# Sync-queue waits ahead of the quad loads, and the tensor engine's wait for the input weights, in a hand-synchronised attention and mixture-of-experts kernel

A Trainium2 kernel in raw Bass, reviewed for correctness before it was run.

## The reference

~~~python
import numpy as np
import jax
import jax.numpy as jnp
def _softmax(x, axis=-1):
    return jax.nn.softmax(x, axis=axis)
def _gelu(x):
    return jax.nn.gelu(x, approximate=True)
def _silu(x):
    return jax.nn.silu(x)
def _sigmoid(x):
    return jax.nn.sigmoid(x)
def _layernorm(x, axis=-1, eps=1e-05):
    m = jnp.mean(x, axis=axis, keepdims=True)
    v = jnp.var(x, axis=axis, keepdims=True)
    return (x - m) / jnp.sqrt(v + eps)
def _scatter_add(tgt, idx, src, axis=0):
    return tgt.at[idx].add(src)
def _segment_sum(src, seg, n):
    return jax.ops.segment_sum(src, seg, n)
kernel_name = 'mk_prb_d1_jaxref_r2_dfc1ee'
def setup_inputs(seed: int=0):
    np.random.seed(seed)
    _w = jnp.asarray
    def _L0_attn_setup():
        import jax, jax.numpy as jnp
        import numpy as np
        import math
        NUM_RFS = 512
        DIM = 512
        OUT_DIM = 512
        B, S = (4, 1024)
        def _rfs(xw, ab, AB, gs):
            dot_products = jnp.einsum('...d,rd->...r', xw, ab[:, None] * gs)
            correction = (0.5 * jnp.sum(xw * xw, axis=-1))[..., None] * (ab * ab)
            return 1.0 / math.sqrt(NUM_RFS) * AB * jnp.exp(dot_products - correction)
        key = jax.random.key(seed)
        k1, k2, k3, k4 = jax.random.split(key, 4)
        x = jax.random.normal(k1, (B, S, DIM), dtype=jnp.float32) * 0.03
        input_weights = jax.random.normal(k2, (OUT_DIM, DIM), dtype=jnp.float32) * 0.03
        xis = jax.random.uniform(k3, (NUM_RFS,), dtype=jnp.float32) * 0.5
        proj_matrix = jax.random.normal(k4, (NUM_RFS, DIM), dtype=jnp.float32)
        return {'x': x, 'input_weights': input_weights, 'xis': xis, 'proj_matrix': proj_matrix}
    _L0_attn_in = _L0_attn_setup()
    def _L0_ffn_setup():
        import jax, jax.numpy as jnp
        import numpy as np
        B, S, H = (2, 256, 512)
        E, I = (64, 256)
        K = 8
        G, TG = (8, 4)
        SCALE = 2.5
        T = B * S
        CAP = 256
        def _moe_forward(x, router_w, gate_w, up_w, down_w, shared_gate_w, shared_up_w, shared_down_w):
            b, s, h = x.shape
            tokens = x.reshape(-1, h)
            t = tokens.shape[0]
            logits = tokens @ router_w
            scores = jax.nn.sigmoid(logits)
            eg = E // G
            group_scores = scores.reshape(t, G, eg).max(axis=-1)
            _, sel_groups = jax.lax.top_k(group_scores, TG)
            group_mask = jnp.zeros((t, G), bool).at[jnp.arange(t)[:, None], sel_groups].set(True)
            expert_mask = jnp.repeat(group_mask, eg, axis=1)
            masked_scores = jnp.where(expert_mask, scores, 0.0)
            topk_w, topk_idx = jax.lax.top_k(masked_scores, K)
            topk_w = topk_w / jnp.clip(topk_w.sum(-1, keepdims=True), 1e-09)
            topk_w = topk_w * SCALE
            flat_e = topk_idx.reshape(-1)
            onehot = jax.nn.one_hot(flat_e, E, dtype=jnp.int32)
            prior = jnp.cumsum(onehot, axis=0) - onehot
            pos = jnp.take_along_axis(prior, flat_e[:, None], axis=1)[:, 0]
            valid = (pos < CAP).astype(tokens.dtype)
            pos_c = jnp.minimum(pos, CAP - 1)
            tidx = jnp.repeat(jnp.arange(t), K)
            dispatch = jnp.zeros((E, CAP, h), tokens.dtype)
            dispatch = dispatch.at[flat_e, pos_c].add(tokens[tidx] * valid[:, None])
            g = jnp.einsum('ech,ehi->eci', dispatch, gate_w)
            u = jnp.einsum('ech,ehi->eci', dispatch, up_w)
            expert_out = jnp.einsum('eci,eih->ech', jax.nn.silu(g) * u, down_w)
            gathered = expert_out[flat_e, pos_c]
            contrib = gathered * (topk_w.reshape(-1) * valid)[:, None]
            output = jnp.zeros((t, h), tokens.dtype).at[tidx].add(contrib)
            sg = jax.nn.silu(tokens @ shared_gate_w) * (tokens @ shared_up_w)
            output = output + sg @ shared_down_w
            return output.reshape(b, s, h)
        key = jax.random.key(seed)
        ks = jax.random.split(key, 9)
        s_h = 1.0 / np.sqrt(H)
        s_i = 1.0 / np.sqrt(I)
        return {'x': jax.random.normal(ks[0], (B, S, H), jnp.float32), 'router_w': jax.random.normal(ks[1], (H, E), jnp.float32) * s_h, 'gate_w': jax.random.normal(ks[2], (E, H, I), jnp.float32) * s_h, 'up_w': jax.random.normal(ks[3], (E, H, I), jnp.float32) * s_h, 'down_w': jax.random.normal(ks[4], (E, I, H), jnp.float32) * s_i, 'shared_gate_w': jax.random.normal(ks[5], (H, I), jnp.float32) * s_h, 'shared_up_w': jax.random.normal(ks[6], (H, I), jnp.float32) * s_h, 'shared_down_w': jax.random.normal(ks[7], (I, H), jnp.float32) * s_i}
    _L0_ffn_in = _L0_ffn_setup()
    _d = {'L0_attn_x': _L0_attn_in['x'], 'L0_attn_input_weights': _L0_attn_in['input_weights'], 'L0_attn_xis': _L0_attn_in['xis'], 'L0_attn_proj_matrix': _L0_attn_in['proj_matrix'], 'L0_ffn_router_w': _L0_ffn_in['router_w'], 'L0_ffn_gate_w': _L0_ffn_in['gate_w'], 'L0_ffn_up_w': _L0_ffn_in['up_w'], 'L0_ffn_down_w': _L0_ffn_in['down_w'], 'L0_ffn_shared_gate_w': _L0_ffn_in['shared_gate_w'], 'L0_ffn_shared_up_w': _L0_ffn_in['shared_up_w'], 'L0_ffn_shared_down_w': _L0_ffn_in['shared_down_w']}
    _x0 = _d['L0_attn_x']
    _d['L0_attn_x'] = jax.random.normal(jax.random.fold_in(jax.random.key(seed), 1), (4, 2048, 512), dtype=_x0.dtype)
    del _x0
    return _d
def reference(L0_attn_x, L0_attn_input_weights, L0_attn_xis, L0_attn_proj_matrix, L0_ffn_router_w, L0_ffn_gate_w, L0_ffn_up_w, L0_ffn_down_w, L0_ffn_shared_gate_w, L0_ffn_shared_up_w, L0_ffn_shared_down_w):
    def _L0_attn_ref(x, input_weights, xis, proj_matrix):
        import jax, jax.numpy as jnp
        import numpy as np
        import math
        NUM_RFS = 512
        DIM = 512
        OUT_DIM = 512
        B, S = (4, 1024)
        def _rfs(xw, ab, AB, gs):
            dot_products = jnp.einsum('...d,rd->...r', xw, ab[:, None] * gs)
            correction = (0.5 * jnp.sum(xw * xw, axis=-1))[..., None] * (ab * ab)
            return 1.0 / math.sqrt(NUM_RFS) * AB * jnp.exp(dot_products - correction)
        ab = xis
        AB = jnp.exp(xis)
        weights = _rfs(input_weights, ab, AB, proj_matrix)
        feats = _rfs(x, ab, AB, proj_matrix)
        return jnp.einsum('bsr,or->bso', feats, weights)
    def _L0_ffn_ref(x, router_w, gate_w, up_w, down_w, shared_gate_w, shared_up_w, shared_down_w):
        import jax, jax.numpy as jnp
        import numpy as np
        B, S, H = (2, 256, 512)
        E, I = (64, 256)
        K = 8
        G, TG = (8, 4)
        SCALE = 2.5
        T = B * S
        CAP = 256
        def _moe_forward(x, router_w, gate_w, up_w, down_w, shared_gate_w, shared_up_w, shared_down_w):
            b, s, h = x.shape
            tokens = x.reshape(-1, h)
            t = tokens.shape[0]
            logits = tokens @ router_w
            scores = jax.nn.sigmoid(logits)
            eg = E // G
            group_scores = scores.reshape(t, G, eg).max(axis=-1)
            _, sel_groups = jax.lax.top_k(group_scores, TG)
            group_mask = jnp.zeros((t, G), bool).at[jnp.arange(t)[:, None], sel_groups].set(True)
            expert_mask = jnp.repeat(group_mask, eg, axis=1)
            masked_scores = jnp.where(expert_mask, scores, 0.0)
            topk_w, topk_idx = jax.lax.top_k(masked_scores, K)
            topk_w = topk_w / jnp.clip(topk_w.sum(-1, keepdims=True), 1e-09)
            topk_w = topk_w * SCALE
            flat_e = topk_idx.reshape(-1)
            onehot = jax.nn.one_hot(flat_e, E, dtype=jnp.int32)
            prior = jnp.cumsum(onehot, axis=0) - onehot
            pos = jnp.take_along_axis(prior, flat_e[:, None], axis=1)[:, 0]
            valid = (pos < CAP).astype(tokens.dtype)
            pos_c = jnp.minimum(pos, CAP - 1)
            tidx = jnp.repeat(jnp.arange(t), K)
            dispatch = jnp.zeros((E, CAP, h), tokens.dtype)
            dispatch = dispatch.at[flat_e, pos_c].add(tokens[tidx] * valid[:, None])
            g = jnp.einsum('ech,ehi->eci', dispatch, gate_w)
            u = jnp.einsum('ech,ehi->eci', dispatch, up_w)
            expert_out = jnp.einsum('eci,eih->ech', jax.nn.silu(g) * u, down_w)
            gathered = expert_out[flat_e, pos_c]
            contrib = gathered * (topk_w.reshape(-1) * valid)[:, None]
            output = jnp.zeros((t, h), tokens.dtype).at[tidx].add(contrib)
            sg = jax.nn.silu(tokens @ shared_gate_w) * (tokens @ shared_up_w)
            output = output + sg @ shared_down_w
            return output.reshape(b, s, h)
        return _moe_forward(x, router_w, gate_w, up_w, down_w, shared_gate_w, shared_up_w, shared_down_w)
    x = L0_attn_x
    xn = _layernorm(x, axis=-1)
    x = x + _L0_attn_ref(xn, L0_attn_input_weights, L0_attn_xis, L0_attn_proj_matrix) + _L0_ffn_ref(xn, L0_ffn_router_w, L0_ffn_gate_w, L0_ffn_up_w, L0_ffn_down_w, L0_ffn_shared_gate_w, L0_ffn_shared_up_w, L0_ffn_shared_down_w)
    return x
_drawn_inputs = setup_inputs
def setup_inputs(seed=0):
    import zlib
    import numpy as np
    out = dict(_drawn_inputs(seed))
    spreads = {}
    factors = {'L0_ffn_router_w': 2.97,
     'L0_ffn_gate_w': 2.981,
     'L0_ffn_up_w': 2.79,
     'L0_ffn_down_w': 2.794}
    for name, (base, spread) in spreads.items():
        noise = np.random.default_rng([zlib.crc32(name.encode()), seed]).standard_normal(out[name].shape)
        drawn = base * np.exp(spread * noise) if base else spread * noise
        out[name] = jnp.asarray(drawn.astype(out[name].dtype))
    for name, factor in factors.items():
        out[name] = (out[name] * factor).astype(out[name].dtype)
    return out
~~~

## The kernel before

This version failed with a semaphore race:

~~~text
SemaphoreRace: PE (I-2729) waits for semaphore $113 iw_loaded1 >= 16, which can be met by SP (I-56) (incremented it to 16) and also by SP (I-57) (incremented it to 32): on hardware the wait may pass after either.
~~~

Parts that the change does not touch are left out, as marked.

~~~python
from contextlib import ExitStack
import concourse.bass as bass
from concourse import mybir
ALU = mybir.AluOpType
ACT = mybir.ActivationFunctionType
F32 = mybir.dt.float32
F32R = mybir.dt.float32r
BF16 = mybir.dt.bfloat16
I32 = mybir.dt.int32
U32 = mybir.dt.uint32
AX_X = mybir.AxisListType.X
P = 128
H = 512
HB = H // P
TOKENS = 8192
GROUP = 512
J = GROUP // P
GROUPS = TOKENS // GROUP
E = 64
EG = 8
RG = E // EG
TOP_GROUPS = 4
K = 8
CAP = 256
CB = CAP // P
I = 256
IB = I // P
SCALE = 2.5
EPS = 1e-5
RSQRT_SEED = 0x5F3759DF
SLOTS = E * CAP
SPARE = CAP
SQ = 32
XN_STD = 64
XN_QUAD = 16 * (HB + P // SQ)
ROW = H + E
GU = 2 * HB * I
DN = IB * H
BLOCKS = TOKENS // P
CHUNK = 4
CHUNKS = E // CHUNK
E_COLS = [slice(48, 48 + CAP), slice(32, 32 + CAP)]
# ... lines 43 to 53 left out
def four(i, k):
    return Turn(i + k // 2, k % 2, 1 - k // 2)
def at_least(eng, sem, value):
    if not (isinstance(value, int) and value <= 0):
        eng.wait_ge(sem, value)
def build(nc, x, iw, xis, proj, router_w, gate_w, up_w, down_w, sgate_w, sup_w, sdown_w, out):
    with ExitStack() as ctx:
        def sb(name, shape, dt=F32):
            return ctx.enter_context(nc.sbuf_tensor(name, shape, dt))
        def ps(name, shape):
            return ctx.enter_context(nc.psum_tensor(name, shape, F32))
        def sem(name):
            return ctx.enter_context(nc.semaphore(name))
        rows = nc.dram_tensor("rows", [TOKENS + SPARE, ROW], F32).ap()
        counts_d = nc.dram_tensor("counts_d", [E, 1 + BLOCKS, P], BF16).ap()
# ... lines 69 to 186 left out
        proj_loaded = [sem(f"proj_loaded{half}") for half in range(2)]
        iw_loaded = [sem(f"iw_loaded{half}") for half in range(2)]
        router_loaded = sem("router_loaded")
        table_made = sem("table_made")
# ... lines 191 to 200 left out
        router_hi_made = sem("router_hi_made")
        router_made = sem("router_made")
        shared_hi_made = sem("shared_hi_made")
        shared_lo_made = sem("shared_lo_made")
        vec_step = sem("vec_step")
        x_loaded = [sem(f"x_loaded{b}") for b in range(2)]
        moments_made = sem("moments_made")
        xn_made = sem("xn_made")
        norm_made = sem("norm_made")
        xn_stored = sem("xn_stored")
        quad_loaded = sem("quad_loaded")
        quad_turned = sem("quad_turned")
        first_kept = sem("first_kept")
        w_made = sem("w_made")
        w_stored = sem("w_stored")
        turned = sem("turned")
        xt_hi_made = sem("xt_hi_made")
        xt_lo_made = sem("xt_lo_made")
        dot_done = sem("dot_done")
        exp_done = sem("exp_done")
        feat_hi_made = sem("feat_hi_made")
        feat_lo_made = sem("feat_lo_made")
        gate_done = sem("gate_done")
        up_done = sem("up_done")
        tanh_done = sem("tanh_done")
        hid_made = sem("hid_made")
        hid_hi_made = sem("hid_hi_made")
        hid_lo_made = sem("hid_lo_made")
        out_done = sem("out_done")
        residual_loaded = [sem(f"residual_loaded{b}") for b in range(2)]
        out_free = sem("out_free")
        out_stored = [sem(f"out_stored{b}") for b in range(2)]
        logits_done = sem("logits_done")
        logits_t_done = sem("logits_t_done")
        logits_t_made = sem("logits_t_made")
        expn_made = sem("expn_made")
        chosen_made = sem("chosen_made")
        counts_done = sem("counts_done")
        earlier_made = sem("earlier_made")
        counts_made = sem("counts_made")
        counts_stored = [sem(f"counts_stored{b}") for b in range(2)]
        chunk_loaded = sem("chunk_loaded")
        past_made = sem("past_made")
        lookup_done = sem("lookup_done")
        signs_summed = sem("signs_summed")
        token_made = sem("token_made")
        spare_made = sem("spare_made")
        slot_cols_made = sem("slot_cols_made")
        gu_loaded = [sem(f"gu_loaded{b}") for b in range(2)]
        dn_loaded = [sem(f"dn_loaded{b}") for b in range(2)]
        gathered = [sem(f"gathered{b}") for b in range(2)]
        slot_w_made = sem("slot_w_made")
        e_turned = sem("e_turned")
        e_xt_hi_made = sem("e_xt_hi_made")
        e_xt_lo_made = sem("e_xt_lo_made")
        egu_hi_made = sem("egu_hi_made")
        egu_lo_made = sem("egu_lo_made")
        edn_hi_made = sem("edn_hi_made")
        edn_lo_made = sem("edn_lo_made")
        e_gate_done = sem("e_gate_done")
        e_up_done = sem("e_up_done")
        silu_done = sem("silu_done")
        e_hid_made = sem("e_hid_made")
        e_hid_hi_made = sem("e_hid_hi_made")
        e_hid_lo_made = sem("e_hid_lo_made")
        down_done = sem("down_done")
        e_out_made = sem("e_out_made")
        added = sem("added")
        x_groups = x.rearrange("b s h -> (b s) h").rearrange("(g j p) h -> g p j h", j=J, p=P)
        x_halves = x.rearrange("b s h -> (b s) h").rearrange("(g a j p) h -> g a p j h", a=2, j=2, p=P)
        x_quads = x.rearrange("b s h -> (b s) h").rearrange("(g q j t) h -> g q t j h", q=P // SQ, j=J, t=SQ)
        rows_squares = rows[0:TOKENS, :].rearrange("(g k t) h -> g t k h", k=J * P // SQ, t=SQ)
        rows_quads = rows[0:TOKENS, :].rearrange("(g q j t) h -> g q t j h", q=P // SQ, j=J, t=SQ)
        rows_groups = rows[0:TOKENS, :].rearrange("(g j p) h -> g p j h", j=J, p=P)
        out_halves = out[0:TOKENS, :].rearrange("(g a j p) h -> g a p j h", a=2, j=2, p=P)
        counts_groups = counts_d[:, 1:, :].rearrange("e (g q j) t -> g j e q t", q=2, j=2)
        chunks_own = counts_d[:, 1:, :].rearrange("(n c) b t -> n b c t", c=CHUNK)
        chunks_prev = counts_d.rearrange("(n c) b t -> n b c t", c=CHUNK)
        block = ctx.enter_context(nc.Block())
        @block.sync
        def _(sp):
            def load_x(g):
                sp.dma_start(xbuf[g.b][:], x_groups[g.n]).then_inc(x_loaded[g.b], 16)
            def load_x_quads(g):
                for q in range(P // SQ):
                    sp.dma_start(xbuf[g.b][q:P:P // SQ], x_quads[g.n, q]).then_inc(x_loaded[g.b], 16)
            def load_gate_up(b, gate, up):
                sp.dma_start(raw[b][:, 0:GU // 2].rearrange("p (c i) -> p c i", c=HB),
                             gate.rearrange("(c p) i -> p c i", p=P)).then_inc(gu_loaded[b], 16)
                sp.dma_start(raw[b][:, GU // 2:GU].rearrange("p (c i) -> p c i", c=HB),
                             up.rearrange("(c p) i -> p c i", p=P)).then_inc(gu_loaded[b], 16)
            def load_rows(place, source, loaded):
                sp.dma_start(place, source.rearrange("(p c) n -> p c n", p=P)).then_inc(loaded, 16)
            def load_down(b, down):
                sp.dma_start(raw[b][:, GU:], down.rearrange("(p c) h -> p (c h)", p=P)).then_inc(dn_loaded[b], 16)
            def load_shared_down(b):
                sp.dma_start(raw[b][:, GU:].rearrange("p (c h) -> p c h", c=IB),
                             sdown_w.rearrange("(c p) h -> p c h", p=P)).then_inc(dn_loaded[b], 16)
            def store_xn(g):
                sp.wait_ge(xn_made, g.n + 1)
                sp.dma_start(rows_groups[g.n][:, :, 1:H], xn[:, :, 1:]).then_inc(xn_stored, 16)
                sp.wait_ge(first_kept, g.n + 1)
                sp.dma_start(rows_groups[g.n][:, :, 0:1], xn_first[:].unsqueeze(2),
                             allow_slow_non_contiguous=True).then_inc(xn_stored, 16)
            def load_quad(g):
                sp.wait_ge(xn_made, g.n + 1)
                sp.wait_ge(norm_made, g.n + 1)
                at_least(sp, quad_turned, 2 * (g.n - 2))
                sp.wait_ge(xn_stored, XN_STD + XN_QUAD * (g.n - 2))
                for b in range(HB):
                    sp.dma_start(quad[b * SQ:(b + 1) * SQ, :], xn_quarters[:, b]).then_inc(quad_loaded, 16)
            def store_xn_quads(g):
                sp.wait_ge(quad_loaded, 16 * HB * (g.n - 1))
                for b in range(HB):
                    at = slice(1 if b == 0 else 0, P)
                    sp.dma_start(rows_squares[g.n][:, :, b * P + at.start:(b + 1) * P],
                                 quad[b * SQ:(b + 1) * SQ, :].rearrange("p (k c) -> p k c", c=P)[:, :, at]).then_inc(
                        xn_stored, 16)
                for q in range(P // SQ):
                    sp.dma_start(rows_quads[g.n, q][:, :, 0:1], xn_first[q:P:P // SQ].unsqueeze(2),
                                 allow_slow_non_contiguous=True).then_inc(xn_stored, 16)
            def store_w(g):
                sp.wait_ge(w_made, g.n + 1)
                sp.dma_start(rows_groups[g.n][:, :, H:ROW], weight[:]).then_inc(w_stored, 16)
            def store_counts(g):
                sp.wait_ge(counts_made, g.n + 1)
                for j in range(2):
                    sp.dma_start(counts_groups[g.n, j], counts[g.b][j * E:(j + 1) * E]).then_inc(
                        counts_stored[g.b], 16)
            def load_chunk(n):
                at_least(sp, past_made, n)
                sp.dma_start(counts_own[:], chunks_own[n]).then_inc(chunk_loaded, 16)
                sp.dma_start(counts_prev[:], chunks_prev[n]).then_inc(chunk_loaded, 16)
            def load_residual(g):
                for a in range(2):
                    at_least(sp, out_stored[a], 16 * g.n)
                    sp.dma_start(outs[a][:], x_halves[g.n, a]).then_inc(residual_loaded[a], 16)
            def store_out(g, a):
                sp.wait_ge(out_free, 2 + J * g.n + 2 * a + 2)
                sp.dma_start(out_halves[g.n, a], outs[a][:]).then_inc(out_stored[a], 16)
            def group(g, first=False):
                nxt, later = g.next(), Turn(g.i + 1, g.b)
                if first:
                    store_xn(nxt)
                else:
                    load_x_quads(later)
                load_residual(g)
                store_out(g, 0)
                store_w(nxt)
                store_counts(nxt)
                load_quad(later)
                store_out(g, 1)
                store_xn_quads(later)
            def before_last_group(g):
                nxt = g.next()
                load_residual(g)
                sp.wait_ge(quad_turned, 2 * (GROUPS - 2))
                load_gate_up(1, gate_w[1], up_w[1])
                load_down(1, down_w[1])
                sp.wait_ge(xt_lo_made, 2 * (GROUPS + 2))
                load_gate_up(0, gate_w[0], up_w[0])
                load_down(0, down_w[0])
                store_out(g, 0)
                store_w(nxt)
                store_counts(nxt)
                store_out(g, 1)
            sp.dma_start(xis_row[:], xis.rearrange("(c p) -> c p", p=P)).then_inc(xis_loaded, 16)
            for source, place, loaded in ((proj, xbuf[1], proj_loaded), (iw, iw_raw, iw_loaded)):
                for half in range(2):
                    at = slice(1 if half == 0 and source is iw else half * H // 2, (half + 1) * H // 2)
                    sp.dma_start(place[:, :, at], source.rearrange("(c p) d -> p c d", p=P)[:, :, at]).then_inc(
                        loaded[half], 16)
            sp.dma_start(iw_raw[:, :, H:], iw.rearrange("(c p) d -> p c d", p=P)[:, :, 0:1],
                         allow_slow_non_contiguous=True).then_inc(iw_loaded[1], 16)
            load_x(turn(0))
            load_rows(router_raw, router_w, router_loaded)
            sp.dma_start(router_first, router_w[0:1, :].to_broadcast([P, E])).then_inc(router_loaded, 16)
            load_rows(shared_raw[:, 0], sgate_w, shared_loaded)
            load_rows(shared_raw[:, 1], sup_w, shared_loaded)
            for m, source in enumerate((sgate_w, sup_w)):
                sp.dma_start(shared_first[:, m], source[0:1, :].to_broadcast([P, I])).then_inc(
                    shared_loaded, 16)
            load_shared_down(0)
            sp.wait_ge(consts_made, 1)
            sp.dma_start(counts_d[:, 0, :], no_count[:]).then_inc(table_made, 16)
            for c in range(SPARE // P):
                at = slice(TOKENS + c * P, TOKENS + (c + 1) * P)
                sp.dma_start(rows[at, :], zeros).then_inc(table_made, 16)
                sp.dma_start(out[at, :], zeros[:, 0:H]).then_inc(table_made, 16)
            sp.wait_ge(turned, 2)
            load_x(turn(1))
            sp.wait_ge(iw_sums_turned, 1)
            store_xn(turn(0))
            load_x_quads(turn(2))
            sp.wait_ge(table_made, 16 * (1 + 2 * SPARE // P))
            store_w(turn(0))
            store_counts(turn(0))
            sp.wait_ge(shared_less_made, 1)
            sp.wait_ge(router_less_made, 1)
            group(turn(0), first=True)
            group(turn(1))
            with sp.Fori(1, GROUPS // 2 - 1) as i:
                for b in range(2):
                    group(Turn(i, b))
            before_last_group(turn(GROUPS - 2))
            load_residual(turn(GROUPS - 1))
            for b in range(2):
                sp.wait_ge(counts_stored[b], 32 * GROUPS // 2)
            load_chunk(0)
            load_chunk(1)
            store_out(turn(GROUPS - 1), 0)
            sp.wait_ge(egu_lo_made, 1)
            load_gate_up(0, gate_w[2], up_w[2])
            load_chunk(2)
# ... lines 415 to 434 left out
        def _(act):
            copy = ACT.Copy
            def features(s, r, hi, scale=None):
                act.wait_ge(dot_done, HB * s + r + 1)
                at_least(act, feat_lo_made, HB * s + r - 1)
                act.activation(feat[:, r % 2], pmm[r % 2], ACT.Exp, scale=ab[:, r:r + 1]).then_inc(exp_done, 1)
                act.wait_ge(exp_done, HB * s + r + 1)
# ... lines 442 to 445 left out
            def hidden(g, i):
                act.wait_ge(gate_done, IB * g.n + i + 1)
                at_least(act, hid_made, IB * g.n + i)
                act.activation(gate_t[:], pmm[0], ACT.Tanh, scale=0.5).then_inc(tanh_done, 1)
            def hidden_hi(g, i):
                act.wait_ge(hid_made, IB * g.n + i + 1)
                act.activation(shid_hi[:, i, :], hid[:], copy).then_inc(hid_hi_made, 1)
            def copy_logits(g):
                act.wait_ge(logits_t_done, g.n + 1)
                at_least(act, chosen_made, g.n)
                act.activation(logits_t, plog[:], copy).then_inc(logits_t_made, 1)
            def exp_logits(g):
# ... lines 458 to 463 left out
            def hi_quad(g, half):
                act.wait_ge(quad_turned, 2 * (g.n - 2) + half + 1)
                act.wait_ge(up_done, IB * (g.n - 1))
                at = slice(2 * half, 2 * half + 2)
# ... lines 468 to 514 left out
            for half in range(2):
                act.wait_ge(iw_loaded[half], 16 * (half + 1))
            for r in range(HB):
                square_sum(r)
# ... lines 519 to 554 left out
            def e_silu(e):
                act.wait_ge(e_gate_done, e.n + 1)
                at_least(act, e_hid_made, e.n)
                act.activation(gate_t[:], pmm[0], ACT.Silu).then_inc(silu_done, 1)
            def e_hidden_hi(e):
# ... lines 560 to 562 left out
            def e_out(e):
                act.wait_ge(slot_w_made, e.n + 1)
                at_least(act, added, 16 * CB * (e.n - 1))
                for c in range(CB):
                    act.wait_ge(down_done, CB * e.n + c + 1)
# ... lines 568 to 598 left out
        def _(dve):
# ... lines 600 to 620 left out
            def turn_quad(g, half):
                dve.wait_ge(quad_loaded, 16 * HB * (g.n - 1))
                at_least(dve, xt_hi_made, 2 * (g.n - 1 + 2) + 2)
                at = slice(2 * half, 2 * half + 2)
                dve.transpose(xt_whole[:, at, :].rearrange("p c (k i) -> p c k i", i=SQ),
                              quad_blocks[:, at]).then_inc(quad_turned, 1)
            def lo_quad(g, half):
                dve.wait_ge(xt_hi_made, 2 * (g.n + 2) + half + 1)
# ... lines 629 to 662 left out
            def normalise(g, base):
                if isinstance(g.n, int) and g.n <= 2:
                    dve.wait_ge(turned, 2 * (g.n + 2))
                    at_least(dve, xn_stored, 32 * g.n)
                else:
                    dve.wait_ge(quad_loaded, 16 * HB * (g.n - 2))
                    dve.wait_ge(xn_stored, XN_STD + XN_QUAD * (g.n - 2))
                std = isinstance(g.n, int) and g.n < 2
                first = xn[:, :, 0] if std else xn_quarters[:, 0, :, 0]
                for j in range(J):
# ... lines 673 to 675 left out
                    else:
                        ins = dve.tensor_scalar(xn_quarters[:, :, j], xbuf[g.b][:, j, :].rearrange(
                            "p (b c) -> p b c", b=HB), mean_var[:, j, 0:1], rstd[:, j:j + 1], ALU.subtract, ALU.mult)
                ins.then_inc(xn_made, 1)
                step(dve.tensor_tensor(rstd2[:], rstd[:], rstd[:], ALU.mult), base)
                dve.wait_ge(xn_made, g.n + 1)
                dve.tensor_copy(xn_first[:], first).then_inc(first_kept, 1)
                dve.wait_ge(first_kept, g.n + 1)
# ... lines 684 to 713 left out
            def weigh(g, base):
                step(dve.tensor_reduce(wsum[:], top[:], AX_X, ALU.add), base)
                step(dve.tensor_scalar(wsum[:], wsum[:], 1e-9, None, ALU.max), base)
                step(dve.reciprocal(wsum[:], wsum[:]), base)
                at_least(dve, w_stored, 16 * g.n)
                step(dve.scalar_tensor_tensor(out=weight[:], in0=taken[:], scalar=0.0, in1=masked[:],
                                              op0=ALU.is_lt, op1=ALU.mult), base)
# ... lines 721 to 723 left out
            def count(g):
                at_least(dve, counts_stored[g.b], 32 * g.i)
                dve.wait_ge(counts_done, g.n + 1)
                dve.tensor_scalar(counts[g.b][:].rearrange("p q t -> p (q t)"), ppos[:, 0:2 * P], float(CAP), None,
                                  ALU.min).then_inc(counts_made, 1)
            def pass_blocks(n):
                dve.wait_ge(chunk_loaded, 32 * (n + 1))
                at_least(dve, lookup_done, 2 * n)
                dve.tensor_tensor(jump[0:BLOCKS, :, 0:P - 1], counts_own[:, :, 0:P - 1],
                                  counts_prev[0:BLOCKS, :, 0:P - 1], ALU.subtract)
# ... lines 734 to 750 left out
            def hidden(g, i, base):
# ... lines 752 to 754 left out
                dve.wait_ge(up_done, IB * g.n + i + 1)
                at_least(dve, hid_hi_made, IB * g.n + i)
                dve.scalar_tensor_tensor(out=hid[:], in0=gate_a[:], scalar=0.5, in1=pmm[1],
                                         op0=ALU.mult, op1=ALU.mult).then_inc(hid_made, 1)
# ... lines 759 to 845 left out
            for half in range(2):
                dve.wait_ge(iw_loaded[half], 16 * (half + 1))
            step(dve.tensor_reduce(iw_sums[:, 1], iw_raw[:, :, 1:], AX_X, ALU.add))
            dve.wait_ge(iw_norm_made, HB - 1)
# ... lines 850 to 912 left out
            def slot_weights(e):
                at_least(dve, e_out_made, CB * (e.n - 3))
                dve.tensor_copy(slot_w[e.q][:].unsqueeze(2), xe[e.b][:, :, bass.ds(H + e.n, 1)]).then_inc(
                    slot_w_made, 1)
# ... lines 917 to 921 left out
            def e_hidden(e):
                dve.wait_ge(silu_done, e.n + 1)
                dve.wait_ge(e_up_done, e.n + 1)
                at_least(dve, e_hid_hi_made, e.n)
                at_least(dve, e_hid_lo_made, e.n)
                dve.tensor_tensor(hid[:], gate_t[:], pmm[1], ALU.mult).then_inc(e_hid_made, 1)
            def e_hidden_lo(e):
# ... lines 929 to 954 left out
        def _(pe):
# ... lines 956 to 961 left out
            def turn_half(n, src, half, psum=ptr, free=None):
                at_least(pe, xt_lo_made, 2 * n + half if free is None else free)
                for h in range(2):
                    for j in range(J):
# ... lines 966 to 980 left out
            def dense_dots(g, blocks=range(HB)):
                pe.wait_ge(xt_lo_made, 2 * (g.n + 2) + 2)
                for r in blocks:
                    if r < 2:
                        at_least(pe, hid_made, IB * g.n)
                    pe.wait_ge(exp_done, HB * (g.n + 1) + r - 1)
                    projected(r, xt_hi[g.b], xt_lo[g.b], final=True).then_inc(dot_done, 1)
# ... lines 988 to 995 left out
                at = [slice(m * HB * I + h * I + i * P, m * HB * I + h * I + (i + 1) * P) for h in range(HB)]
                ins = products(pmm[m], [(sgu_hi[:, at[h]], sgu_lo[:, at[h]], xt_hi[g.b][:, h, :],
                                         xt_lo[g.b][:, h, :]) for h in blocks],
                               first=0 in blocks, final=final)
                if final:
                    ins.then_inc((gate_done, up_done)[m], 1)
            def logits(g):
                pe.wait_ge(xt_lo_made, 2 * (g.n + 2) + 2)
                at_least(pe, expn_made, g.n)
                for h in range(HB):
                    for part in (xt_hi, xt_lo):
                        ins = pe.matmul(plog[:], router[:, h, :], part[g.b][:, h, :],
                                        start=(h == 0 and part is xt_hi),
                                        stop=(h == HB - 1 and part is xt_lo))
                ins.then_inc(logits_t_done, 1)
            def fold_logits(g):
                pe.wait_ge(logits_t_made, g.n + 1)
                for j in range(J):
                    ins = pe.matmul(plog[:, j * E:(j + 1) * E], logits_t[:, j * P:(j + 1) * P], fold[:],
                                    start=True, stop=True)
                ins.then_inc(logits_done, 1)
            def count(g):
                pe.wait_ge(earlier_made, J * g.n + J)
                at_least(pe, counts_made, g.n)
                for q in range(2):
                    at = ppos[:, q * P:(q + 1) * P]
                    pe.matmul(at, chosen[:, 2 * q:2 * q + 2, :], upto[:], start=True, stop=False)
                    ins = pe.matmul(at, earlier[g.b][:, 2 * q:2 * q + 2, :], ones[:], start=False, stop=True)
                ins.then_inc(counts_done, 1)
            def look_up(n):
                pe.wait_ge(past_made, n + 1)
                at_least(pe, slot_cols_made, n)
                for q in range(2):
                    for e in range(2):
                        for c in range(CB):
                            ins = pe.matmul(plook[q][:, e, c, :], past[:, 2 * q + e, c * P:(c + 1) * P],
                                            jump[:, 2 * q + e, :], start=True, stop=True)
                    ins.then_inc(lookup_done, 1)
            def attention(g, j):
                at = slice(j * P, (j + 1) * P)
                pe.wait_ge(feat_lo_made, HB * (g.n + 2))
                pe.wait_ge(out_free, J * g.n + j + 1)
                products(pout[j % 2], [(feat_hi[:, r, at], feat_lo[:, r, at], wt_hi[:, r, :], wt_lo[:, r, :])
                                          for r in range(HB)], final=False)
            def shared_down(g, j):
                at = slice(j * P, (j + 1) * P)
                pe.wait_ge(hid_lo_made, IB * (g.n + 1))
                products(pout[j % 2], [(shid_hi[:, i, at], shid_lo[:, i, at], sdn_hi[:, i * H:(i + 1) * H],
                                           sdn_lo[:, i * H:(i + 1) * H]) for i in range(IB)],
                         first=False).then_inc(out_done, 1)
            def output(g, j):
                attention(g, j)
                shared_down(g, j)
            def group(g):
                nxt = g.next()
                first = isinstance(g.n, int) and g.n == 0
                dense_dots(g, range(1 if first else 0, HB))
                if first:
                    pe.wait_ge(xn_made, nxt.n + 1)
                    pe.wait_ge(norm_made, nxt.n + 1)
                    turn_half(nxt.n + 2, xn, 0)
                    pe.wait_ge(shared_lo_made, 1)
                shared_products(g, 0, 0)
                if first:
                    turn_half(nxt.n + 2, xn, 1)
                    count(g)
                shared_products(g, 0, 1)
                logits(nxt)
                shared_products(g, 1, 0, (0, 1))
                fold_logits(nxt)
                shared_products(g, 1, 0, (2, 3))
                shared_products(g, 1, 1)
                attention(g, 0)
                attention(g, 1)
                if first:
                    pe.wait_ge(shared_lo_made, 2)
                shared_down(g, 0)
                shared_down(g, 1)
                count(nxt)
                output(g, 2)
                output(g, 3)
            def last_group(g):
                dense_dots(g)
                for m in range(2):
                    shared_products(g, 0, m)
                pe.wait_ge(expn_made, GROUPS)
                look_up(0)
                attention(g, 0)
                for m in range(2):
                    shared_products(g, 1, m)
                attention(g, 1)
                shared_down(g, 0)
                shared_down(g, 1)
                look_up(1)
                output(g, 2)
                attention(g, 3)
            pe.wait_ge(ident_made, 1)
            pe.wait_ge(xis_loaded, 16)
            pe.transpose(ppos[:, 0:HB], xis_row[:], ident[0:HB, 0:HB]).then_inc(xis_turned, 1)
            pe.wait_ge(proj_copied, 2)
            turn_half(0, xn, 0, free=0)
            turn_half(0, xn, 1, psum=pmm2, free=0)
            pe.wait_ge(less_made, 1)
            turn_six(less3).then_inc(less_turned, 1)
            for half in range(2):
                pe.wait_ge(iw_loaded[half], 16)
            pe.wait_ge(pads_made, 1)
            turn_half(1, iw_raw, 0, psum=pout2, free=0)
            turn_half(1, iw_raw, 1, free=1)
            pe.wait_ge(xt_lo_made, 3)
            projected(0, xt_hi[1], xt_lo[1], (0, 1))
            pe.wait_ge(xt_lo_made, 4)
            projected(0, xt_hi[1], xt_lo[1], (2, 3))
            pe.wait_ge(iw_sums_made, 1)
            pe.wait_ge(less_row_made, 1)
            turn_six(iw_sums3).then_inc(iw_sums_turned, 1)
            projected(1, xt_hi[1], xt_lo[1])
            pe.wait_ge(iw_row_made, 1)
            for r in range(2):
                iw_correction(r)
            for r in range(2, HB):
                pe.wait_ge(exp_done, r - 1)
                if r == HB - 1:
                    pe.wait_ge(xn_made, 1)
                    pe.wait_ge(norm_made, 1)
                    turn_half(2, xn, 0, psum=pout2, free=3)
                    turn_half(2, xn, 1, free=4)
                projected(r, xt_hi[1], xt_lo[1])
                iw_correction(r)
            pe.wait_ge(router_made, 1)
            logits(turn(0))
            dense_dots(turn(0), (0,))
            pe.wait_ge(consts_made, 1)
            fold_logits(turn(0))
            group(turn(0))
            group(turn(1))
            with pe.Fori(1, GROUPS // 2 - 1) as i:
                for b in range(2):
                    group(Turn(i, b))
            group(turn(GROUPS - 2))
            last_group(turn(GROUPS - 1))
            def e_turn(e):
                pe.wait_ge(gathered[e.b], 16 * CB * (e.i + 1))
                at_least(pe, e_xt_lo_made, e.n)
                for h in range(HB):
                    for c in range(CB):
                        ins = pe.transpose(ptr_e[:, h, c * P:(c + 1) * P], xe[e.b][:, c, h * P:(h + 1) * P],
                                           ident[:])
                ins.then_inc(e_turned, 1)
            def e_gate_up(e, parts=(0, 1)):
                pe.wait_ge(e_xt_lo_made, e.n + 1)
                pe.wait_ge(egu_lo_made, e.n + 1)
                at_least(pe, e_hid_made, e.n)
                for m in parts:
                    for i in range(IB):
                        at = [slice(m * HB * I + h * I + i * P, m * HB * I + h * I + (i + 1) * P)
                              for h in range(HB)]
                        ins = products(pmm[m][:, i * CAP:(i + 1) * CAP], [
                            (egu_hi[e.b][:, at[h]], egu_lo[e.b][:, at[h]], xt_hi[e.b][:, h, E_COLS[e.b]],
                             xt_lo[e.b][:, h, E_COLS[e.b]]) for h in range(HB)])
                    ins.then_inc((e_gate_done, e_up_done)[m], 1)
            def e_down(e):
                pe.wait_ge(e_hid_lo_made, e.n + 1)
                pe.wait_ge(edn_lo_made, e.n + 1)
                for c in range(CB):
                    at_least(pe, e_out_made, CB * (e.n - 1) + c + 1)
                    at = slice(c * P, (c + 1) * P)
                    products(pout[c], [
                        (hid_hi[:, e.b, i, at], hid_lo[:, e.b, i, at], edn_hi[e.b][:, i * H:(i + 1) * H],
                         edn_lo[e.b][:, i * H:(i + 1) * H]) for i in range(IB)]).then_inc(down_done, 1)
            e_turn(turn(0))
            shared_down(turn(GROUPS - 1), 3)
            e_gate_up(turn(0), (0,))
            e_turn(turn(1))
            e_gate_up(turn(0), (1,))
            pe.wait_ge(out_free, 2 + J * GROUPS)
            e_turn(turn(2))
            e_gate_up(turn(1))
            e_down(turn(0))
            with pe.Fori(0, CHUNKS - 2) as m:
                for k in range(CHUNK):
                    e = four(2 * m + 1, k)
                    e_turn(e.next())
                    e_gate_up(e)
                    if k == 1:
                        look_up(m + 2)
                    e_down(e.prev())
            for n in range(E - 6, E - 1):
                e_turn(turn(n + 1))
                e_gate_up(turn(n))
                e_down(turn(n - 1))
            e_gate_up(turn(E - 1))
            e_down(turn(E - 2))
            e_down(turn(E - 1))
        @block.gpsimd
        def _(pool):
            steps = [0]
            def step(ins):
                ins.then_inc(pool_step, 1)
                steps[0] += 1
            def wait_apart(sem, value, sink=pool_sink):
                pool.wait_ge(sem, value)
                pool.tensor_tensor(sink[:], pool_carrier[:], pool_carrier[:], ALU.add)
            step(pool.memset(ident[:], 0.0))
            pool.wait_ge(pool_step, steps[0])
            pool.affine_select(out=ident[:], in_=ident[:], compare_op=ALU.not_equal, fill=1.0, base=0,
                               pattern=[[-1, P]], channel_multiplier=1).then_inc(ident_made, 1)
            step(pool.memset(pool_carrier[:], 0.0))
            step(pool.memset(upto[:], 1.0))
            step(pool.memset(ones[:], 1.0))
            step(pool.memset(lower[:], 1.0))
# ... lines 1207 to 1238 left out
            with pool.Fori(0, GROUPS // 2) as i:
                for b in range(2):
                    g = Turn(i, b)
                    pool.wait_ge(chosen_made, g.n + 1)
                    for j in range(J):
                        at_least(pool, earlier_made, J * g.n + j)
                        after = earlier[b][:, j + 1, :] if j < J - 1 else earlier[1 - b][:, 0, :]
                        pool.tensor_tensor(after, earlier[b][:, j, :], chosen[:, j, :], ALU.add).then_inc(
# ... lines 1247 to 1254 left out
            def add_rows(e):
                at_least(pool, added, 16 * CB * e.n)
                for c in range(CB):
                    at = CB * e.n + c
# ... lines 1259 to 1263 left out
            pool.wait_ge(slot_cols_made, 1)
            pool.wait_ge(xn_stored, XN_STD + XN_QUAD * (GROUPS - 2))
            pool.wait_ge(w_stored, 16 * GROUPS)
            for n in range(E):
# ... lines 1268 to 1280 left out
_INS = ['L0_attn_x', 'L0_attn_input_weights', 'L0_attn_xis', 'L0_attn_proj_matrix', 'L0_ffn_router_w',
        'L0_ffn_gate_w', 'L0_ffn_up_w', 'L0_ffn_down_w', 'L0_ffn_shared_gate_w', 'L0_ffn_shared_up_w',
        'L0_ffn_shared_down_w']
def kernel(**inputs):
# ... lines 1285 to 1290 left out
    for name in _INS:
        a = _np.ascontiguousarray(inputs[name])
        arrays[f"in_{name}_dram"] = a
        args.append(nc.dram_tensor(f"in_{name}_dram", a.shape, _mybir.dt.from_np(a.dtype), kind="ExternalInput").ap())
    args.append(nc.dram_tensor("out_0_dram", (TOKENS + SPARE, H), _mybir.dt.from_np(_np.dtype("float32")),
# ... lines 1296 to 1300 left out
~~~

## The change

The tensor engine now waits for the full count of each input-weight semaphore before it transposes `iw_raw`. The second half has two loads on its semaphore, so its wait becomes 32, as on the scalar and vector engines. In `load_quad` the sync engine keeps only the wait on `norm_made`. The vector engine reaches that increment only after the conditions of the other three waits hold, or the sync engine has already passed a wait that implies them, so each group costs the queue fewer instructions.

~~~diff
--- before.py
+++ after.py
@@ -302,12 +302,9 @@
                 sp.wait_ge(first_kept, g.n + 1)
                 sp.dma_start(rows_groups[g.n][:, :, 0:1], xn_first[:].unsqueeze(2),
                              allow_slow_non_contiguous=True).then_inc(xn_stored, 16)
             def load_quad(g):
-                sp.wait_ge(xn_made, g.n + 1)
                 sp.wait_ge(norm_made, g.n + 1)
-                at_least(sp, quad_turned, 2 * (g.n - 2))
-                sp.wait_ge(xn_stored, XN_STD + XN_QUAD * (g.n - 2))
                 for b in range(HB):
                     sp.dma_start(quad[b * SQ:(b + 1) * SQ, :], xn_quarters[:, b]).then_inc(quad_loaded, 16)
             def store_xn_quads(g):
                 sp.wait_ge(quad_loaded, 16 * HB * (g.n - 1))
@@ -1097,9 +1094,9 @@
             turn_half(0, xn, 1, psum=pmm2, free=0)
             pe.wait_ge(less_made, 1)
             turn_six(less3).then_inc(less_turned, 1)
             for half in range(2):
-                pe.wait_ge(iw_loaded[half], 16)
+                pe.wait_ge(iw_loaded[half], 16 * (half + 1))
             pe.wait_ge(pads_made, 1)
             turn_half(1, iw_raw, 0, psum=pout2, free=0)
             turn_half(1, iw_raw, 1, free=1)
             pe.wait_ge(xt_lo_made, 3)
~~~

## The check

The check is the build for the chip, then a run in the instruction-level simulator with its race detector on. The run must end, and the outputs must be finite and agree with the reference within bounds. The ways it can end:

A. it passes
B. a data race: two accesses to the same memory (SBUF, PSUM or DRAM) that nothing orders, a PSUM bank conflict among them
C. a semaphore race: a wait that different increments can meet, or an increment or clear that is not ordered with a wait and can change what the wait sees
D. deadlock or hang: instructions wait on each other for ever, whether the build finds the cycle, the simulator stops, or the run times out
E. NaN or inf turns up in an output or on the way
F. wrong values: finite, but they differ from the reference by more than the check allows
G. a read of memory that was never written or still holds another tile's data, or an access out of bounds
H. the build refuses the kernel: no space, an operand or instruction that the hardware rules do not allow, or a check of the builder such as low-precision accumulation
I. the chip stops the program with an error

## The review, before the run

**Input-weight wait.** `iw_loaded[0]` receives one DMA (16). `iw_loaded[1]` receives its half plus `iw_raw[:, :, H:]` (32). The PE wait `16 * (half + 1)` asks for exactly 16 and 32, so no partial count can satisfy it. ScalarE and VectorE already use the same values. SP issues all three loads before its first wait, so the larger count cannot deadlock. The reported race is closed.

**`load_quad`, the `xn_made` wait.** The DMA reads `xn_quarters`. In `normalise`, DVE runs `dve.wait_ge(xn_made, g.n + 1)`, copies `xn_first`, then waits on `first_kept`. The norm goes over column 0, so its write must follow that copy. The increment itself is in omitted lines, but `norm_made >= g.n + 1` then implies `xn_made >= g.n + 1`.

**`load_quad`, the `xn_stored` wait.** The load overwrites `quad`, which the DMAs of `store_xn_quads(g-1)` read.
- For n > 2, `normalise(g)` waits for `XN_STD + XN_QUAD * (g.n - 2)`, the very value removed.
- For n = 2, the first branch waits for `32 * g.n` = 64, which equals `XN_STD`.
- Per group the count is 16·(4+4) = 128 = `XN_QUAD`, so every store is included.

The order passes through DVE to `norm_made` and on to SP.

**`load_quad`, the `quad_turned` wait.** DVE's `turn_quad(g-1)` must have finished reading `quad`. In SP's `group(g)` the load is for g+2 and needs `quad_turned >= 2g`.
- Just before it, `store_counts(nxt)` waits for `counts_made >= g+2`.
- That needs PE `count(nxt)`, which follows `logits(nxt)` and its wait `xt_lo_made >= 2g+8`.
- `lo_quad(g+1, 1)` waits for `xt_hi_made`. ACT's `hi_quad` waits for `quad_turned >= 2(g-1)+2 = 2g`.

The bound is therefore implied, also at the first load of the loop. For group 2 the old bound was 0.

**Semaphore counts after the removal.**
- `quad_loaded` rises by 64 per group. `load_quad(g+1)` is issued after `norm_made` for g+1, and `normalise(g+1)` had waited for all 64 of group g. Two groups' loads never share the count in flight.
- `xn_stored` for group g is raised only after `load_quad(g)`, so after the DVE wait that uses the previous total.
- The DVE increments of `norm_made` come in program order.

**What relied on the old waits.**
- `load_x_quads(g+2)` overwrites `xbuf[g.b]`. `norm_made` from `load_quad(g)` orders it after `normalise(g)`. For group 1 the wait in `store_xn` does this.
- `store_xn_quads` reads `xn_first`, kept before `norm_made`.
- Fewer waits cannot add a deadlock.

**Other visible counts.** `table_made` gets 5 DMAs and is waited at 80. `counts_stored`, `chunk_loaded` and `gathered` are waited at full totals. `added` is serialised by `add_rows`.

**Least trust.** `before_last_group` waits for `quad_turned` 28 before `load_gate_up(1, ...)`, which suggests that `raw[1]` shares bytes with `quad`. The stores of group 15 also read `quad`, and no visible wait there covers their `xn_stored`. The Trainium skill's DMA page says that DMAs on one queue are not ordered by that alone. If the two overlap, this is a data race. The allocation is among the omitted lines, and this code is untouched.

The earlier failure also came early in the program, so later omitted code may not have been exercised. The partial waits on `shared_loaded`, `router_loaded` and `gu_loaded` cannot be seen.

**Shapes and numerics.** The diff changes no instruction's operands, dtypes or arithmetic. Only hidden pre-existing errors could give wrong values or NaN.

Chances: A 0.64, B 0.13, C 0.08, D 0.03, E 0.02, F 0.05, G 0.02, H 0.02, I 0.01.

Forecast: A

## The result

The version failed with a data race.

~~~text
RaceCondition: Single-core race (core 0)
WRITE(raw1) without proper synchronization with prior op READ(raw1) that updates xn_stored to 1744, but this WRITE only waited on xn_stored >= 1728. Both are SDMA packets (numbered per (queue, engine) ring, over the whole run, in the order their producers registered them): prior is packets on HWDGE queue of SP (qSPDynamicHW) engines 0,1,2,3,4,5,6,7,8,9,10,11,12,13,14,15 (#341 on engine 0); current is packets on HWDGE queue of SP (qSPDynamicHW) engines 0,1,2,3,4,5,6,7,8,9,10,11,12,13,14,15 (#351 on engine 0): the two DMAs spray these bytes over their engines differently (or the simulator does n [cut]
Prior Instruction I-362 :  SP DMACopy out=[dt.float32@rows_set:R[SP_tmp_360][[576, 32], [18432, 16], [1, 127]], R64[SP_bcreg1_lo:SP_bcreg1_hi]] in=[dt.float32@raw1_set+1:[[3072, 32], [128, 16], [1, 127]], R64[SP_bcreg1_lo:SP_bcreg1_hi]] queue=qSPDynamicHW mode=Copy oob_is_err=True cce_op=AluOpType.bypass single_packet=False ant_dge_precooked=True  update:S[xn_stored]+=16
Current Instruction I-403 :  SP DMACopy wait:S[quad_turned]>=28 out=[dt.float32@raw1_set:[[3072, 128], [256, 4], [1, 256]]] in=[dt.float32@in_L0_ffn_gate_w_dram_set+131072:[[256, 128], [32768, 4], [1, 256]]] queue=qSPDynamicHW mode=Copy oob_is_err=True cce_op=AluOpType.bypass single_packet=False ant_dge_precooked=True  update:S[gu_loaded1]+=16
~~~

## The repair

A later version passed the same check. Against the failing version:

~~~diff
--- before.py
+++ after.py
@@ -345,18 +345,19 @@
                 store_out(g, 0)
                 store_w(nxt)
                 store_counts(nxt)
                 load_quad(later)
                 store_out(g, 1)
                 store_xn_quads(later)
             def before_last_group(g):
                 nxt = g.next()
                 load_residual(g)
+                sp.wait_ge(xn_stored, XN_STD + XN_QUAD * (GROUPS - 2))
                 sp.wait_ge(quad_turned, 2 * (GROUPS - 2))
                 load_gate_up(1, gate_w[1], up_w[1])
                 load_down(1, down_w[1])
                 sp.wait_ge(xt_lo_made, 2 * (GROUPS + 2))
                 load_gate_up(0, gate_w[0], up_w[0])
                 load_down(0, down_w[0])
                 store_out(g, 0)
                 store_w(nxt)
                 store_counts(nxt)
~~~

## Why

**Fault.** `before_last_group` starts overwriting `raw[1]` while the last quad stores may still be reading it.

The lines in SP's order are:
- The last loop trip is group 13, because `sp.Fori(1, GROUPS // 2 - 1)` runs i = 1 to 6 with b = 0 and 1. There `later` is group 15, and the trip ends with `load_quad(later)`, `store_out(g, 1)` and `store_xn_quads(later)`.
- `before_last_group(turn(GROUPS - 2))` follows. After `load_residual(g)` it runs `sp.wait_ge(quad_turned, 2 * (GROUPS - 2))`, which is 28, and then `load_gate_up(1, gate_w[1], up_w[1])`.

The message shows that `quad` lies in `raw[1]`. The source of the store is `raw1_set+1` with a partition step of 3072, which is GU + DN = 2048 + 1024. A `quad` row is 16 blocks of 128, or 2048 columns. The gate load writes columns 0 to 1023 of all 128 partitions, so the two overlap.

**Arithmetic.**
- Groups 0 and 1 contribute `XN_STD` = 64 to `xn_stored`. Each later group contributes `XN_QUAD` = 128.
- After group 14 the count is 64 + 13·128 = 1728.
- The first store of group 15 raises it to 1744. It is the b = 0 slice, which skips column 0. That matches the `+1` offset and the 127 columns in the message.
- All stores together reach 64 + 14·128 = 1856.

SP knows only 1728. `normalise(15)` waits for `XN_STD + XN_QUAD * (g.n - 2)` = 1728, and SP inherits that through `norm_made` in `load_quad(15)`.

`quad_turned >= 28` shows that DVE has finished reading `quad`. It says nothing of the stores. `turn_quad(15)` and `store_xn_quads(15)` both start from `quad_loaded` = 64·14 = 896 and then run side by side.

`load_residual(14)` waits for `out_stored` = 224. Those increments come from `store_out` up to group 13, and SP issued the last of them before `store_xn_quads(15)`. They do not help.

**What the change did.** It did not create this race. The removed wait in `load_quad`, `sp.wait_ge(xn_stored, XN_STD + XN_QUAD * (g.n - 2))`, also gives 1728 for group 15. The other three lines removed or corrected concern neither these stores nor this load. The corrected PE wait on `iw_loaded` removed the earlier report, and the run then reached this fault. That the version before would have shown the same race with only the PE wait corrected is not run.

**Repair.** The one added line is `sp.wait_ge(xn_stored, XN_STD + XN_QUAD * (GROUPS - 2))`, which is 1856. That is the total of all increments, so the wait passes only when every store of group 15 has completed, its reads of `quad` included.

A smaller value such as 1792 would not do. The four quad stores and the four first-column stores share the semaphore, so a partial count does not say which of them finished.

The line covers the gate load and the up load, since both follow it on SP. It cannot deadlock: SP has already issued all the stores counted, and they wait on nothing further. The `quad_turned` wait stays, since the count of the stores says nothing of DVE's reads. The repair adds the missing order, so it is a cure and not a way round the checker. The later version passed.

**Not settled.** The end of the message is cut. No run shows whether the bytes would have come out wrong.

## On a chip

It could do harm: the Trainium skill's page "DMA: Bandwidth & Descriptors" says that nothing orders DMAs across the 16 engines, and the tool names as a reason that the two DMAs spray these bytes over their engines differently, with an alternative that the cut hides. Gate weights of expert 1 could then be stored into `rows` in place of normalised values of group 15, which the experts gather later. How often the timing would allow it is not shown; the load is issued several DMAs after the stores on the same queue, so the window may be narrow.

## The review in hindsight

The review named the cause and chose another letter. Under "Least trust" it wrote that "The stores of group 15 also read `quad`, and no visible wait there covers their `xn_stored`" and "If the two overlap, this is a data race", and then gave B 0.13.

It treated the overlap as unknown because the allocation was left out. The visible code gave two signs, the first of which the review had noted. Directly before `load_gate_up(1, ...)`, `sp.wait_ge(quad_turned, 2 * (GROUPS - 2))` has no evident purpose unless the load overwrites `quad`. The rearrangement in `store_xn_quads`, with k = `J * P // SQ` = 16 blocks of `P`, gives 2048 columns, exactly `GU`.

It also set against the suspicion that "this code is untouched". The earlier run had stopped on a wait in the PE prologue, so untouched later code had not been shown clean. The review said as much of later omitted code in its next sentence but did not let it weigh here.

One more sum would have completed the case: SP's bound is 1728, the last stores end at 1856, and the only visible wait that asks for 1856 is on the Pool queue.

Its argument that the removed waits were implied is consistent with the result: the 1728 in the message is the bound it derived through `normalise`.

## What to carry to other kernels

When a buffer changes use, list every reader of its last contents and find the wait that covers each one; a wait for the compute engine that read it does not by itself cover a DMA that stores from it. Check the last trip of a loop apart, because inside the loop a wait of the next trip may cover the stores, and after the last trip there may be none. A fix for one reported race says nothing of code the earlier run did not get to. Being later on the same DMA queue is not an order across the 16 engines.
